# A change to a kernel

A Trainium2 kernel in raw Bass. Each change is traced through the code before it is run; then its result is given, and at the end why.

## The inputs

The reference program's inputs, by name, type and shape:

~~~text
x: float32 [64, 64, 512]
itok_B_0_7: int32 [64]
L0_cond_Wg: float32 [512, 2048]
L0_cond_Wu: float32 [512, 2048]
L0_cond_Wd: float32 [2048, 512]
L0_cond_Ag: float32 [8, 512, 16]
L0_cond_Bg: float32 [8, 16, 2048]
L0_cond_Au: float32 [8, 512, 16]
L0_cond_Bu: float32 [8, 16, 2048]
L0_cond_Ad: float32 [8, 2048, 16]
L0_cond_Bd: float32 [8, 16, 512]
L1_cond_weights: float32 [8, 64, 64]
~~~

## The kernel

This version passes the check below. Parts that the changes do not touch are left out, as marked.

~~~python
from contextlib import ExitStack
import concourse.bass as bass
from concourse import mybir
F32 = mybir.dt.float32
F32R = mybir.dt.float32r
I32 = mybir.dt.int32
ALU = mybir.AluOpType
ACT = mybir.ActivationFunctionType
P = 128
BATCH, SEQ, D, I = 64, 64, 512, 2048
ADAPTERS, RANK = 8, 16
CH = I // P
KT = D // P
GROUPS, GT, HALF = 4, 1024, 512
STEPS = GROUPS * CH
SLOTS = GT // SEQ
QUADS, QS = 4, 4
QT, QR = QS * SEQ, QS * RANK
LATE_T = 5
BLK = 2 * HALF
WB = 2 * P
PIECE = 2
PIECES = CH // PIECE
BC = 2 * WB
GATHER = SLOTS * 16
PAIRS, KC = 16, CH // 2
PPG = PAIRS // GROUPS
HD = D // 2
TR = 2 * RANK
WHI, AHI, WLO, ALO = 0, HD, HD + TR, 2 * HD + TR
WIDE, SLIM = 2 * HD + 2 * TR, 2 * HD
B11, B12, B21, B22, T1, T2, T3, NT4 = range(8)
A11, A12, A22, S1, S2, S3, S4 = range(7)
XOPS = (B11, T1, T2, B21, T3, B22, NT4)
X_ORDER = [(B11, B21, T1, T2, T3, B22, NT4)] + [XOPS] * (GROUPS - 1)
PRODUCTS = 7
H11, HS1, H22, HS2, H12, HS3, HS4 = range(PRODUCTS)
WD11, WDT1, WDN4, WDT2, WD21, WDT3, WD22 = range(PRODUCTS)
WD_ORDER = (WDT1, WD11, WDT2, WDN4, WD21, WDT3, WD22)
AD_SLOTS = (WD11, WDT1, WDN4, WD21)
AD_SLOT_AFTER = ((4, 5, 6, 6), (1, 2, 4, 5))
KIB4 = 4096
def cond_resid_kernel(nc, x, xg, idx, packed, wd, a_gu, b_gu, a_d, b_d, w1, slot_mask, tok_mask, eye, out):
    ctx = ExitStack()
    with ctx:
        def sem(name):
            return ctx.enter_context(nc.semaphore(name))
        slab = ctx.enter_context(nc.sbuf_tensor("slab", [P, 53208], F32))
        base = nc.sbuf_base - 53208 * 4
        def at(name, offset, shape, dt=F32):
            return nc.alloc_sbuf_tensor_at(name, shape, dt, offset=base + offset)
        xst = [at(f"xst{k}", k * KIB4, [P, BLK]) for k in range(8)]
        xo_hi = [at(f"xo_hi{k}", 32768 + k * 8192, [P, BLK], F32R) for k in range(7)]
        xo_lo = [at(f"xo_lo{k}", 32768 + k * 8192 + KIB4, [P, BLK], F32R) for k in range(7)]
        raw = [at(f"raw{i}", 90112 + i * KIB4, [P, 4 * WB]) for i in range(2)]
        wsum = at("wsum", 98304, [P, 4 * WB])
        w_hi = [at(f"w_hi{i}", 102400 + i * 14336, [P, 7 * WB], F32R) for i in range(2)]
        w_lo = [at(f"w_lo{i}", 102400 + i * 14336 + 7168, [P, 7 * WB], F32R) for i in range(2)]
        p1_s = at("p1_s", 131072, [P, HALF])
        p5_s = at("p5_s", 133120, [P, HALF])
        u2_s = at("u2_s", 135168, [P, HALF])
        v22 = at("v22", 137216, [P, HALF])
        h_f = [at(f"h_f{i}", 139264 + i * KIB4, [P, GT]) for i in range(2)]
        bq = [at(f"bq{i}", 147456 + i * 16384, [P, QUADS, PIECE, BC], F32R) for i in range(2)]
        t_st = [[at(f"t_st{u}{i}", 180224 + i * 8192 + u * KIB4, [P, GT], F32R) for i in range(2)] for u in range(2)]
        a_all = at("a_all", 196608, [P, ADAPTERS, KT * 2, RANK])
        aq = [at("aq", 200704, [P, KT * 2, RANK, QS])] + [at(f"aq{q}", 202752 + q * 2048, [P, KT * 2, RANK, QS])
                                                        for q in range(1, QUADS)]
        bq_raw = at("bq_raw", 139264, [P, QUADS, PIECE, WB])
        t_f = at("t_f", 202752, [P, QT])
# ... lines 71 to 105 left out
        ps = [ctx.enter_context(nc.psum_tensor(f"ps{i}", [P, 2 * D], F32)) for i in range(4)]
        RA = [ps[0][:, 0:D], ps[2][:, 0:D]]
        RB = [ps[0][:, D:2 * D], ps[2][:, D:2 * D]]
        RC = [ps[1][:, 0:D], ps[3][:, 0:D]]
        RD = ps[3][:, D:2 * D]
        RT = ps[1][:, D:2 * D]
        T_BANKS = [RT, RA[1], RB[1], RC[1]]
        h_dram = nc.dram_tensor("h_dram", (PAIRS, PRODUCTS, P, KC, P), F32, kind="Internal").ap()
        wd_dram = nc.dram_tensor("wd_dram", (2, P, KC, HD), F32, kind="Internal").ap()
        bd_dram = nc.dram_tensor("bd_dram", (ADAPTERS, 3, RANK, D), F32, kind="Internal").ap()
        w1_dram = nc.dram_tensor("w1_dram", (2, ADAPTERS, SEQ, SEQ), F32, kind="Internal").ap()
        b_dram = nc.dram_tensor("b_dram", (PIECES, ADAPTERS, RANK, PIECE * BC), F32, kind="Internal").ap()
        idx_in, a_in, const_in = sem("idx_in"), sem("a_in"), sem("const_in")
        x_in = [sem(f"x_in{k}") for k in range(4)]
        w_in = [sem(f"w_in{i}") for i in range(2)]
        b_in, b_stored, bq_raw_in = sem("b_in"), sem("b_stored"), [sem(f"bq_raw_in{i}") for i in range(2)]
        bq0_hi_done, bq0_lo_done = sem("bq0_hi_done"), sem("bq0_lo_done")
        bq_in = [sem(f"bq_in{i}") for i in range(4)]
        h_stored = [sem(f"h_stored{i}") for i in range(PRODUCTS)]
        hs1_done, hs2_done, hs3_done, hs4_done = sem("hs1_done"), sem("hs2_done"), sem("hs3_done"), sem("hs4_done")
        x_added = {k: sem(f"x_added_{n}") for k, n in ((T1, "t1"), (T2, "t2"), (T3, "t3"), (NT4, "nt4"))}
        t3_first = sem("t3_first")
        x_hi_done, x_lo_done = sem("x_hi_done"), sem("x_lo_done")
        w_added, w_hi_done, w_lo_done = sem("w_added"), sem("w_hi_done"), sem("w_lo_done")
        b_hi_done, b_lo_done = sem("b_hi_done"), sem("b_lo_done")
        a_gathered, t_done, t_masked = sem("a_gathered"), sem("t_done"), sem("t_masked")
        t_hi_done, t_lo_done = sem("t_hi_done"), sem("t_lo_done")
        p1_done, p2_done, p3_done, p4_done = sem("p1_done"), sem("p2_done"), sem("p3_done"), sem("p4_done")
        p5_done, p6_done, p7_done, l22_done = sem("p5_done"), sem("p6_done"), sem("p7_done"), sem("l22_done")
        p1_kept, p5_kept, u2_kept = sem("p1_kept"), sem("p5_kept"), sem("u2_kept")
        c11_done, u3_done, v22_done, c12_done = sem("c11_done"), sem("u3_done"), sem("v22_done"), sem("c12_done")
        silu1_done, silu2_done = sem("silu1_done"), sem("silu2_done")
        h1_done, h2_done = sem("h1_done"), sem("h2_done")
# ... lines 139 to 169 left out
        def number(eng, b):
            return eng.value_load(idx_i[0:1, b:b + 1], min_val=0, max_val=ADAPTERS - 1)
# ... lines 172 to 177 left out
        def x_turn(g, k):
            return 7 * g + X_ORDER[g].index(XOPS[k])
        def piece_of(g, k):
            return PIECES - 1 - k if g % 2 else k
        def chunk_of(s):
            g, c = divmod(s, CH)
            return piece_of(g, c // PIECE) * PIECE + c % PIECE
        def fresh(s):
            return s < STEPS and (s < CH or s % CH >= PIECE)
        def load_no(s):
            return s - PIECE * (s // CH)
        block = ctx.enter_context(nc.Block())
        @block.sync
        def _(sp):
            def load_w(s):
                n = load_no(s)
                if n >= 2:
                    sp.wait_ge(w_lo_done, 3 * (n - 2) + 1)
                    sp.wait_ge(w_added, 4 * (n - 1))
                sp.dma_start(raw[s % 2][:, :], packed[chunk_of(s)]).then_inc(w_in[s % 2], 16)
            def load_x(g):
                sp.wait_ge(x_lo_done, 7 * g)
# ... lines 200 to 374 left out
        def _(pool):
            def gather_a(g, q):
                if g:
                    pool.wait_ge(t_done, g * QUADS + q)
                for s in range(QS):
                    a = number(pool, g * SLOTS + q * QS + s)
                    pool.tensor_copy(aq[q if g == 0 else 0][:, :, :, s], a_all[:, bass.ds(a, 1), :, :].rearrange("p a k r -> p (a k) r"))\
                        .then_inc(a_gathered, 1)
            def load_b(i):
                if i:
                    pool.wait_ge(b_lo_done, i)
                pool.dma_start(b_raw[:, :, :], b_gu[(i + 1) % PIECES].rearrange("a r k c -> (a r) k c")).then_inc(b_in, 16)
# ... lines 387 to 391 left out
                pool.wait_ge(b_lo_done, i + 1)
                pool.dma_start(b_dram[(i + 1) % PIECES].rearrange("a r c -> (a r) c"),
                               b_hl[:, :, :].bitcast(F32).rearrange("p k c -> p (k c)")).then_inc(b_stored, 16)
            def bq0_lo(pair):
                q = slice(2 * pair, 2 * pair + 2)
                pool.wait_ge(bq0_hi_done, pair + 1)
                pool.tensor_tensor(bq[0][:, q, :, WB:2 * WB], bq_raw[:, q, :, :], bq[0][:, q, :, 0:WB].bitcast(F32),
                                   ALU.subtract).then_inc(bq0_lo_done, 1)
            def store_sum(s, op, tile, col):
                g, k = s // CH, chunk_of(s) // 2
                pool.dma_start(h_dram[PPG * g:PPG * (g + 1), op, :, k, :].rearrange("q p t -> p q t"),
# ... lines 403 to 460 left out
                    pool.wait_ge(y_done[j], p + 1)
                    pool.dma_start(out[p, :, j], xs[p % 3][:, j, :]).then_inc(y_stored[p % 3], 16)
            load_b(0)
            pool.wait_ge(x_in[B12], 16)
            pool.wait_ge(x_in[B22], 16)
            pool.tensor_tensor(xst[T3][:, :], xst[B22][:, :], xst[B12][:, :], ALU.subtract).then_inc(t3_first, 1)
            b_lo(0)
            store_b(0)
            pool.wait_ge(idx_in, 16)
            pool.wait_ge(a_in, 16)
            for q in range(QUADS):
                gather_a(0, q)
            load_b(1)
            for pair in range(2):
                bq0_lo(pair)
            for s in range(1, STEPS):
                g, c = divmod(s, CH)
                late = LATE_T if g == 0 else 0
# ... lines 479 to 481 left out
                    if s + 1 < PIECES:
                        load_b(s + 1)
                if g + 1 < GROUPS and 4 <= c - late < 8:
                    gather_a(g + 1, c - late - 4)
                if s == 2 * CH:
                    load_tables()
                if s == 2 * CH + 3:
# ... lines 489 to 509 left out
        def _(act):
            act.dma_start(idx_i[0:1, :], idx).then_inc(idx_in, 16)
            act.dma_start(xst[B21][:, :], xg[0, :, B21]).then_inc(x_in[B21], 16)
            act.dma_start(xst[B22][:, :], xg[0, :, B22]).then_inc(x_in[B22], 16)
            act.dma_start(a_all[:, :, :, :], a_gu).then_inc(a_in, 16)
            act.dma_start(smask[:, :], slot_mask).then_inc(const_in, 16)
            act.dma_start(tmask[:, :], tok_mask).then_inc(const_in, 16)
            act.dma_start(eye_f[:, :], eye).then_inc(const_in, 16)
            def hi(dst, src):
                return act.activation(dst, src, ACT.Copy)
            def x_hi(g, k):
                src = XOPS[k]
                if src < 4:
                    act.wait_ge(x_in[src], 16 * (g + 1))
                elif g == 0 and src == T3:
                    act.wait_ge(t3_first, 1)
                else:
                    act.wait_ge(x_added[src], g if src == T3 else g + 1)
                if g:
                    freed = (p1_done, p5_done, p6_done, p2_done, p7_done, p3_done, p4_done)[k]
                    act.wait_ge(freed, CH * g)
                hi(xo_hi[k][:, :], xst[src][:, :]).then_inc(x_hi_done, 1)
            def w_hi_raw(s):
                act.wait_ge(w_in[s % 2], 16 * (load_no(s) // 2 + 1))
                if s >= 2:
                    act.wait_ge(p4_done, s - 1)
                hi(w_hi[s % 2][:, 0:3 * WB], raw[s % 2][:, 0:3 * WB]).then_inc(w_hi_done, 1)
            def w_hi_sum(s, half):
                act.wait_ge(w_added, 4 * load_no(s) + 3 + half)
                a = half * 2 * WB
                hi(w_hi[s % 2][:, 3 * WB + a:5 * WB + a], wsum[:, a:a + 2 * WB]).then_inc(w_hi_done, 1)
            def b_hi(i):
                act.wait_ge(b_in, 16 * (i + 1))
                if i:
                    act.wait_ge(b_stored, 16 * i)
                hi(b_hl[:, :, 0:WB], b_raw[:, :, :]).then_inc(b_hi_done, 1)
            def bq0_hi(pair):
                q = slice(2 * pair, 2 * pair + 2)
                act.wait_ge(bq_raw_in[pair], 16 * SLOTS // 2)
                hi(bq[0][:, q, :, 0:WB], bq_raw[:, q, :, :]).then_inc(bq0_hi_done, 1)
            def t_hi(g, q):
                i = g * QUADS + q
                act.wait_ge(t_masked, i + 1)
                if g == 1 and q == 0:
                    act.wait_ge(b_stored, 16 * PIECES)
                if g == GROUPS - 1 and q == 0:
                    act.wait_ge(tab_stored, 16 * 5)
                cols = slice(q * QT, (q + 1) * QT)
                hi(t_st[0][g % 2][0:QR, cols], t_f[0:QR, :]).then_inc(t_hi_done, 1)
                hi(t_st[1][g % 2][QR:P, cols], t_f[QR:P, :]).then_inc(t_hi_done, 1)
            def keep_p1(s):
                act.wait_ge(p1_done, s + 1)
                if s:
                    act.wait_ge(h1_done, s)
                act.activation(p1_s[:, :], RA[s % 2], ACT.Copy).then_inc(p1_kept, 1)
            def keep_p5(s):
                act.wait_ge(p5_done, s + 1)
                if s:
                    act.wait_ge(u3_done, s)
                act.activation(p5_s[:, :], RC[s % 2], ACT.Copy).then_inc(p5_kept, 1)
            def keep_u2(s):
                act.wait_ge(p6_done, s + 1)
                if s:
                    act.wait_ge(h2_done, s)
                act.activation(u2_s[:, :], RA[s % 2], ACT.Copy).then_inc(u2_kept, 1)
            def silu_1(s):
                act.wait_ge(c11_done, s + 1)
                act.activation(p1_s[:, :], p1_s[:, :], ACT.Silu).then_inc(silu1_done, 1)
# ... lines 578 to 644 left out
            def clear_mix():
                act.wait_ge(mix_zero, 1)
                act.wait_ge(h1_done, STEPS)
                act.wait_ge(u3_done, STEPS)
                for i in range(2):
                    hi(mix_hi[i][:, :, :], zeros[:, :, :]).then_inc(mix_clear, 1)
                    hi(mix_lo[i][:, :, :], zeros[:, :, :]).then_inc(mix_clear, 1)
# ... lines 652 to 663 left out
            def x_first(op):
                x_hi(0, XOPS.index(op))
            x_first(B11)
            w_hi_raw(0)
            x_first(B21)
            b_hi(0)
            w_hi_sum(0, 0)
            keep_p1(0)
            x_first(T1)
            x_first(T2)
            w_hi_sum(0, 1)
            x_first(T3)
            x_first(B22)
            t_hi(0, 0)
            keep_p5(0)
            x_first(NT4)
            t_hi(0, 1)
            keep_u2(0)
            w_hi_raw(1)
            t_hi(0, 2)
            bq0_hi(0)
            w_hi_sum(1, 0)
            t_hi(0, 3)
            w_hi_sum(1, 1)
            bq0_hi(1)
            silu_1(0)
            silu_2(0)
            act.wait_ge(const_in, 48)
# ... lines 692 to 778 left out
        def _(dve):
            def lo(dst, src, hi):
                return dve.tensor_tensor(dst, src, hi.bitcast(F32), ALU.subtract)
            def x_add(g, k, half):
                dst, a, b, op = ((T3, B22, B12, ALU.subtract), (T1, B12, B11, ALU.subtract),
                                 (T2, B22, T1, ALU.subtract), (NT4, B21, T2, ALU.subtract))[k]
                for src in (a, b):
                    if src < 4:
                        dve.wait_ge(x_in[src], 16 * (g + 1))
                    else:
                        dve.wait_ge(x_added[src], g + 1)
                cols = slice(0, BLK) if half is None else slice(half * HALF, (half + 1) * HALF)
                m = dve.tensor_tensor(xst[dst][:, cols], xst[a][:, cols], xst[b][:, cols], op)
                if half != 0:
                    m.then_inc(x_added[dst], 1)
# ... lines 794 to 796 left out
            def w_add(s, k):
# ... lines 798 to 800 left out
                n = load_no(s)
                if k == 0:
                    dve.wait_ge(w_in[s % 2], 16 * (n // 2 + 1))
                    if n:
                        dve.wait_ge(w_hi_done, 3 * n)
                    dve.tensor_tensor(w[0], c[3], c[2], ALU.add).then_inc(w_added, 1)
                if k == 1:
                    dve.tensor_tensor(w[2], c[0], c[3], ALU.subtract).then_inc(w_added, 1)
                if k == 2:
                    dve.wait_ge(w_added, 4 * n + 1)
                    dve.tensor_tensor(w[1], w[0], c[0], ALU.subtract).then_inc(w_added, 1)
                if k == 3:
                    dve.wait_ge(w_added, 4 * n + 3)
                    dve.tensor_tensor(w[3], c[1], w[1], ALU.subtract).then_inc(w_added, 1)
            def w_lo_raw(s):
                dve.wait_ge(w_hi_done, 3 * load_no(s) + 1)
                lo(w_lo[s % 2][:, 0:3 * WB], raw[s % 2][:, 0:3 * WB], w_hi[s % 2][:, 0:3 * WB]).then_inc(w_lo_done, 1)
            def w_lo_sum(s, half):
                dve.wait_ge(w_hi_done, 3 * load_no(s) + 2 + half)
                a, b = half * 2 * WB, 3 * WB + half * 2 * WB
                lo(w_lo[s % 2][:, b:b + 2 * WB], wsum[:, a:a + 2 * WB], w_hi[s % 2][:, b:b + 2 * WB])\
                    .then_inc(w_lo_done, 1)
            def t_mask(g, q):
                i = g * QUADS + q
                dve.wait_ge(t_done, i + 1)
                if i:
                    dve.wait_ge(t_lo_done, 2 * i)
                bank = T_BANKS[q] if g == 0 else RT
                dve.tensor_tensor(t_f[:, :].rearrange("p (b t) -> p b t", t=SEQ),
                                  bank[:, 0:QT].rearrange("p (b t) -> p b t", t=SEQ),
                                  smask[:, :].unsqueeze(2).to_broadcast([P, QS, SEQ]), ALU.mult).then_inc(t_masked, 1)
            def t_lo(g, q):
                i = g * QUADS + q
                cols = slice(q * QT, (q + 1) * QT)
                gate, up = t_st[0][g % 2], t_st[1][g % 2]
                dve.wait_ge(t_hi_done, 2 * i + 1)
                lo(gate[QR:P, cols], t_f[0:QR, :], gate[0:QR, cols]).then_inc(t_lo_done, 1)
                dve.wait_ge(t_hi_done, 2 * i + 2)
                lo(up[0:QR, cols], t_f[QR:P, :], up[QR:P, cols]).then_inc(t_lo_done, 1)
            def make_c11(s):
                dve.wait_ge(p2_done, s + 1)
                dve.wait_ge(p1_kept, s + 1)
                dve.tensor_tensor(p1_s[:, :], RB[s % 2], p1_s[:, :], ALU.add).then_inc(c11_done, 1)
            def make_u3(s):
                dve.wait_ge(p7_done, s + 1)
                dve.wait_ge(p5_kept, s + 1)
                if s:
                    dve.wait_ge(h2_done, s)
                dve.tensor_tensor(v22[:, :], RA[s % 2], p5_s[:, :], ALU.add).then_inc(u3_done, 1)
            def make_c22(s):
                dve.wait_ge(l22_done, s + 1)
                dve.wait_ge(u3_done, s + 1)
                dve.tensor_tensor(v22[:, :], RD, v22[:, :], ALU.add).then_inc(v22_done, 1)
            def make_c12(s):
                dve.wait_ge(p3_done, s + 1)
                dve.wait_ge(u2_kept, s + 1)
                dve.tensor_tensor(u2_s[:, :], RC[s % 2], u2_s[:, :], ALU.add).then_inc(c12_done, 1)
            def make_h2(s):
                if s < 2:
# ... lines 860 to 1026 left out
            def x_first(op):
                x_lo(0, XOPS.index(op))
            x_first(B11)
            w_lo_raw(0)
            x_first(B21)
            for k in range(4):
                w_add(0, k)
            x_add(0, 1, None)
            w_lo_sum(0, 0)
            x_add(0, 2, None)
            x_first(T1)
            x_first(T2)
            w_lo_sum(0, 1)
            dve.wait_ge(const_in, 48)
            t_mask(0, 0)
            x_first(T3)
            t_lo(0, 0)
            x_add(0, 3, None)
            x_first(B22)
            t_mask(0, 1)
            x_first(NT4)
            t_lo(0, 1)
            for k in range(4):
                w_add(1, k)
            w_lo_raw(1)
            t_mask(0, 2)
            make_u3(0)
            t_lo(0, 2)
            w_lo_sum(1, 0)
            t_mask(0, 3)
            t_lo(0, 3)
            w_lo_sum(1, 1)
            make_c11(0)
            make_c22(0)
            make_c12(0)
            for s in range(1, STEPS - 1):
                g, c = divmod(s, CH)
                first, last = c == 0 and g > 0, c == CH - 1 and g + 1 < GROUPS
# ... lines 1065 to 1209 left out
        def _(pe):
            def prod(bank, s, w, k, start):
                a = w * WB
                for kk in range(2):
                    wc, xc = slice(a + kk * P, a + (kk + 1) * P), slice(kk * HALF, (kk + 1) * HALF)
                    st = w_hi[s % 2][:, wc], w_lo[s % 2][:, wc]
                    mv = xo_hi[k][:, xc], xo_lo[k][:, xc]
                    pe.matmul(bank, st[0], mv[0], start=start and kk == 0, stop=False, skip_group_check=True)
                    pe.matmul(bank, st[0], mv[1], start=False, stop=False, skip_group_check=True)
                    m = pe.matmul(bank, st[1], mv[0], start=False, stop=kk == 1, skip_group_check=True)
                return m
            def lora(bank, s, u, pair, start):
                g, c = divmod(s, CH)
                b = bq[(s // PIECE) % 2]
                for part in range(2):
                    for i in range(2):
                        q = pair * 2 + i
                        a = part * WB + u * P
                        m = pe.matmul(bank[:, i * QT:(i + 1) * QT], b[:, q, c % PIECE, a:a + P],
                                      t_st[u][g % 2][:, q * QT:(q + 1) * QT], start=start and part == i == 0,
                                      stop=part == i == 1, skip_group_check=True)
                return m
            def lora_a(g, q):
                i = g * QUADS + q
                pe.wait_ge(a_gathered, QS * (i + 1))
                if q == 0:
                    for k in range(4):
                        pe.wait_ge(x_in[k], 16 * (g + 1))
# ... lines 1238 to 1241 left out
                n = slice((q % 2) * QT, (q % 2 + 1) * QT)
                for k in range(KT):
                    src = xst[(B11, B12, B21, B22)[2 * (k // 2) + q // 2]][:, (k % 2) * HALF:(k % 2 + 1) * HALF]
                    m = pe.matmul(bank[:, 0:QT], a[:, k * 2:k * 2 + 2, :, :].rearrange("p u r s -> p (u r s)"),
                                  src[:, n], start=k == 0, stop=k == KT - 1)
                m.then_inc(t_done, 1)
            def step_0():
                def ready(op):
                    pe.wait_ge(x_lo_done, x_turn(0, XOPS.index(op)) + 1)
                pe.wait_ge(w_lo_done, 1)
                ready(B11)
                prod(RA[0], 0, A11, 0, True).then_inc(p1_done, 1)
                ready(B21)
                prod(RB[0], 0, A12, 3, True)
                lora_a(0, 0)
                lora_a(0, 1)
                pe.wait_ge(w_lo_done, 2)
                ready(T1)
                prod(RC[0], 0, S1, 1, True).then_inc(p5_done, 1)
                lora_a(0, 2)
                pe.wait_ge(p1_kept, 1)
                ready(T2)
                prod(RA[0], 0, S2, 2, False).then_inc(p6_done, 1)
                lora_a(0, 3)
                pe.wait_ge(u2_kept, 1)
                pe.wait_ge(w_lo_done, 3)
                ready(T3)
                prod(RA[0], 0, S3, 4, False).then_inc(p7_done, 1)
                pe.wait_ge(p5_kept, 1)
                ready(B22)
                prod(RC[0], 0, S4, 5, False)
                pe.wait_ge(u3_done, 1)
                ready(NT4)
                prod(RA[0], 0, A22, 6, False)
                pe.wait_ge(bq0_lo_done, 1)
                pe.wait_ge(t_lo_done, 4)
                lora(RB[0], 0, 0, 0, False).then_inc(p2_done, 1)
                lora(RA[0], 0, 1, 0, False).then_inc(p4_done, 1)
                pe.wait_ge(bq0_lo_done, 2)
                pe.wait_ge(t_lo_done, 2 * QUADS)
                lora(RD, 0, 1, 1, True).then_inc(l22_done, 1)
                lora(RC[0], 0, 0, 1, False).then_inc(p3_done, 1)
            def step(s):
                g, c = divmod(s, CH)
                par = s % 2
                new = c == 0
                n_w = load_no(s)
                pe.wait_ge(w_lo_done, 3 * n_w + 1)
                if new:
                    pe.wait_ge(x_lo_done, 7 * g + 1)
                if s == 1:
                    pe.wait_ge(t_masked, QUADS)
                if s >= 2:
                    pe.wait_ge(h1_done, s - 1)
                prod(RA[par], s, A11, 0, True).then_inc(p1_done, 1)
                pe.wait_ge(w_lo_done, 3 * n_w + 2)
                if new:
                    pe.wait_ge(x_lo_done, 7 * g + 2)
                if s >= 2:
                    pe.wait_ge(c12_done, s - 1)
                prod(RC[par], s, S1, 1, True).then_inc(p5_done, 1)
                if s % PIECE == 0:
# ... lines 1304 to 1306 left out
                    pe.wait_ge(t_lo_done, 2 * QUADS * (g + 1))
                pe.wait_ge(v22_done, s)
                lora(RD, s, 1, 1, True).then_inc(l22_done, 1)
                pe.wait_ge(p1_kept, s + 1)
                if new:
                    pe.wait_ge(x_lo_done, 7 * g + 3)
                prod(RA[par], s, S2, 2, False).then_inc(p6_done, 1)
# ... lines 1314 to 1316 left out
                    pe.wait_ge(x_lo_done, 7 * g + 4)
                prod(RB[par], s, A12, 3, True)
                lora(RB[par], s, 0, 0, False).then_inc(p2_done, 1)
                pe.wait_ge(u2_kept, s + 1)
                pe.wait_ge(w_lo_done, 3 * n_w + 3)
                if new:
                    pe.wait_ge(x_lo_done, 7 * g + 5)
                prod(RA[par], s, S3, 4, False).then_inc(p7_done, 1)
                pe.wait_ge(p5_kept, s + 1)
                if new:
                    pe.wait_ge(x_lo_done, 7 * g + 6)
                prod(RC[par], s, S4, 5, False)
                lora(RC[par], s, 0, 1, False).then_inc(p3_done, 1)
                pe.wait_ge(u3_done, s + 1)
                if new:
                    pe.wait_ge(x_lo_done, 7 * g + 7)
                prod(RA[par], s, A22, 6, False)
# ... lines 1334 to 1421 left out
def kernel(x, itok_B_0_7, L0_cond_Wg, L0_cond_Wu, L0_cond_Wd, L0_cond_Ag, L0_cond_Bg, L0_cond_Au,
# ... lines 1423 to 1431 left out
    def lora_a(a, n):
        return np.asarray(a).reshape(ADAPTERS, n, P, RANK).transpose(2, 0, 1, 3)
    def by_chunk(b):
        return np.asarray(b).reshape(ADAPTERS, RANK, PIECES, PIECE, P)
    arrays = {
# ... lines 1437 to 1440 left out
                                     quarter(L0_cond_Wu, 0)], axis=2)),
        "wd": ar(np.asarray(L0_cond_Wd).reshape(KC, 2, P, 2, HD).transpose(1, 3, 2, 0, 4).reshape(4, P, KC, HD)),
        "a_gu": ar(np.stack([lora_a(L0_cond_Ag, KT), lora_a(L0_cond_Au, KT)], axis=3)
                   .reshape(P, ADAPTERS, KT * 2, RANK)),
        "b_gu": ar(np.stack([by_chunk(L0_cond_Bg), by_chunk(L0_cond_Bu)], axis=4)
                   .transpose(2, 0, 1, 3, 4, 5).reshape(PIECES, ADAPTERS, RANK, PIECE, WB)),
        "a_d": ar(lora_a(L0_cond_Ad, CH).reshape(P, ADAPTERS, KC, 2, RANK).transpose(1, 0, 3, 2, 4)
# ... lines 1448 to 1455 left out
    args = [nc.dram_tensor(n, a.shape, mybir.dt.from_np(a.dtype), kind="ExternalInput").ap()
            for n, a in arrays.items()]
    out = nc.dram_tensor("y_out_dram", (PAIRS, P, 2, D), F32, kind="ExternalOutput").ap()
# ... lines 1459 to 1463 left out
~~~

## The check

Each version is built for the chip and then run in the instruction-level simulator with its race detector on. The run must end, and the outputs must be finite and agree with the reference within bounds. A version can fail by a data race, a semaphore race, a deadlock, NaN or inf, wrong values, a read of memory that it has not written, or a refusal by the build. The simulator fills memory that was never written with NaN and refuses most reads of bytes that still belong to an earlier tile.

## Change 1, to the kernel above

~~~diff
--- before.py
+++ after.py
@@ -32,7 +32,7 @@
 B11, B12, B21, B22, T1, T2, T3, NT4 = range(8)
 A11, A12, A22, S1, S2, S3, S4 = range(7)
 XOPS = (B11, T1, T2, B21, T3, B22, NT4)
-X_ORDER = [(B11, B21, T1, T2, T3, B22, NT4)] + [XOPS] * (GROUPS - 1)
+X_ORDER = [(B11, B21, B22, T1, T2, T3, NT4)] + [XOPS] * (GROUPS - 1)
 PRODUCTS = 7
 H11, HS1, H22, HS2, H12, HS3, HS4 = range(PRODUCTS)
 WD11, WDT1, WDN4, WDT2, WD21, WDT3, WD22 = range(PRODUCTS)
@@ -63,8 +63,7 @@
         h_f = [at(f"h_f{i}", 139264 + i * KIB4, [P, GT]) for i in range(2)]
         bq = [at(f"bq{i}", 147456 + i * 16384, [P, QUADS, PIECE, BC], F32R) for i in range(2)]
         t_st = [[at(f"t_st{u}{i}", 180224 + i * 8192 + u * KIB4, [P, GT], F32R) for i in range(2)] for u in range(2)]
-        a_all = at("a_all", 196608, [P, ADAPTERS, KT * 2, RANK])
-        aq = [at("aq", 200704, [P, KT * 2, RANK, QS])] + [at(f"aq{q}", 202752 + q * 2048, [P, KT * 2, RANK, QS])
+        aq = [at("aq", 200704, [P, QS, KT * 2, RANK])] + [at(f"aq{q}", 202752 + q * 2048, [P, QS, KT * 2, RANK])
                                                         for q in range(1, QUADS)]
         bq_raw = at("bq_raw", 139264, [P, QUADS, PIECE, WB])
         t_f = at("t_f", 202752, [P, QT])
@@ -115,7 +114,7 @@
         bd_dram = nc.dram_tensor("bd_dram", (ADAPTERS, 3, RANK, D), F32, kind="Internal").ap()
         w1_dram = nc.dram_tensor("w1_dram", (2, ADAPTERS, SEQ, SEQ), F32, kind="Internal").ap()
         b_dram = nc.dram_tensor("b_dram", (PIECES, ADAPTERS, RANK, PIECE * BC), F32, kind="Internal").ap()
-        idx_in, a_in, const_in = sem("idx_in"), sem("a_in"), sem("const_in")
+        idx_in, const_in = sem("idx_in"), sem("const_in")
         x_in = [sem(f"x_in{k}") for k in range(4)]
         w_in = [sem(f"w_in{i}") for i in range(2)]
         b_in, b_stored, bq_raw_in = sem("b_in"), sem("b_stored"), [sem(f"bq_raw_in{i}") for i in range(2)]
@@ -124,7 +123,7 @@
         h_stored = [sem(f"h_stored{i}") for i in range(PRODUCTS)]
         hs1_done, hs2_done, hs3_done, hs4_done = sem("hs1_done"), sem("hs2_done"), sem("hs3_done"), sem("hs4_done")
         x_added = {k: sem(f"x_added_{n}") for k, n in ((T1, "t1"), (T2, "t2"), (T3, "t3"), (NT4, "nt4"))}
-        t3_first = sem("t3_first")
+        b12_hi_done, b12_lo_done = sem("b12_hi_done"), sem("b12_lo_done")
         x_hi_done, x_lo_done = sem("x_hi_done"), sem("x_lo_done")
         w_added, w_hi_done, w_lo_done = sem("w_added"), sem("w_hi_done"), sem("w_lo_done")
         b_hi_done, b_lo_done = sem("b_hi_done"), sem("b_lo_done")
@@ -191,9 +190,11 @@
         def _(sp):
             def load_w(s):
                 n = load_no(s)
-                if n >= 2:
+                if n == 2:
+                    sp.wait_ge(w_lo_done, 3)
+                if n >= 3:
                     sp.wait_ge(w_lo_done, 3 * (n - 2) + 1)
-                    sp.wait_ge(w_added, 4 * (n - 1))
+                    sp.wait_ge(w_added, 4 * (n - 2))
                 sp.dma_start(raw[s % 2][:, :], packed[chunk_of(s)]).then_inc(w_in[s % 2], 16)
             def load_x(g):
                 sp.wait_ge(x_lo_done, 7 * g)
@@ -378,8 +379,8 @@
                     pool.wait_ge(t_done, g * QUADS + q)
                 for s in range(QS):
                     a = number(pool, g * SLOTS + q * QS + s)
-                    pool.tensor_copy(aq[q if g == 0 else 0][:, :, :, s], a_all[:, bass.ds(a, 1), :, :].rearrange("p a k r -> p (a k) r"))\
-                        .then_inc(a_gathered, 1)
+                    pool.dma_start(aq[q if g == 0 else 0][:, s, :, :].rearrange("p k r -> p (k r)"),
+                                   a_gu[bass.ds(a, 1)].rearrange("a p c -> (a p) c")).then_inc(a_gathered, 16)
             def load_b(i):
                 if i:
                     pool.wait_ge(b_lo_done, i)
@@ -392,11 +393,6 @@
                 pool.wait_ge(b_lo_done, i + 1)
                 pool.dma_start(b_dram[(i + 1) % PIECES].rearrange("a r c -> (a r) c"),
                                b_hl[:, :, :].bitcast(F32).rearrange("p k c -> p (k c)")).then_inc(b_stored, 16)
-            def bq0_lo(pair):
-                q = slice(2 * pair, 2 * pair + 2)
-                pool.wait_ge(bq0_hi_done, pair + 1)
-                pool.tensor_tensor(bq[0][:, q, :, WB:2 * WB], bq_raw[:, q, :, :], bq[0][:, q, :, 0:WB].bitcast(F32),
-                                   ALU.subtract).then_inc(bq0_lo_done, 1)
             def store_sum(s, op, tile, col):
                 g, k = s // CH, chunk_of(s) // 2
                 pool.dma_start(h_dram[PPG * g:PPG * (g + 1), op, :, k, :].rearrange("q p t -> p q t"),
@@ -461,18 +457,14 @@
                     pool.wait_ge(y_done[j], p + 1)
                     pool.dma_start(out[p, :, j], xs[p % 3][:, j, :]).then_inc(y_stored[p % 3], 16)
             load_b(0)
-            pool.wait_ge(x_in[B12], 16)
-            pool.wait_ge(x_in[B22], 16)
-            pool.tensor_tensor(xst[T3][:, :], xst[B22][:, :], xst[B12][:, :], ALU.subtract).then_inc(t3_first, 1)
+            pool.wait_ge(idx_in, 16)
+            for q in range(2):
+                gather_a(0, q)
             b_lo(0)
             store_b(0)
-            pool.wait_ge(idx_in, 16)
-            pool.wait_ge(a_in, 16)
-            for q in range(QUADS):
+            for q in range(2, QUADS):
                 gather_a(0, q)
             load_b(1)
-            for pair in range(2):
-                bq0_lo(pair)
             for s in range(1, STEPS):
                 g, c = divmod(s, CH)
                 late = LATE_T if g == 0 else 0
@@ -511,7 +503,6 @@
             act.dma_start(idx_i[0:1, :], idx).then_inc(idx_in, 16)
             act.dma_start(xst[B21][:, :], xg[0, :, B21]).then_inc(x_in[B21], 16)
             act.dma_start(xst[B22][:, :], xg[0, :, B22]).then_inc(x_in[B22], 16)
-            act.dma_start(a_all[:, :, :, :], a_gu).then_inc(a_in, 16)
             act.dma_start(smask[:, :], slot_mask).then_inc(const_in, 16)
             act.dma_start(tmask[:, :], tok_mask).then_inc(const_in, 16)
             act.dma_start(eye_f[:, :], eye).then_inc(const_in, 16)
@@ -521,10 +512,10 @@
                 src = XOPS[k]
                 if src < 4:
                     act.wait_ge(x_in[src], 16 * (g + 1))
-                elif g == 0 and src == T3:
-                    act.wait_ge(t3_first, 1)
                 else:
-                    act.wait_ge(x_added[src], g if src == T3 else g + 1)
+                    act.wait_ge(x_added[src], g + 1)
+                if g == 0 and src == NT4:
+                    act.wait_ge(p7_done, 1)
                 if g:
                     freed = (p1_done, p5_done, p6_done, p2_done, p7_done, p3_done, p4_done)[k]
                     act.wait_ge(freed, CH * g)
@@ -534,8 +525,15 @@
                 if s >= 2:
                     act.wait_ge(p4_done, s - 1)
                 hi(w_hi[s % 2][:, 0:3 * WB], raw[s % 2][:, 0:3 * WB]).then_inc(w_hi_done, 1)
+            def w_hi_first(part):
+                act.wait_ge(w_in[0], 16)
+                cols = (slice(0, WB), slice(WB, 3 * WB), slice(3 * WB, 4 * WB))[part]
+                hi(w_hi[0][:, cols], raw[0][:, cols]).then_inc(w_hi_done, 1)
+            def x_hi_b12():
+                act.wait_ge(x_in[B12], 16)
+                hi(xo_hi[6][:, :], xst[B12][:, :]).then_inc(b12_hi_done, 1)
             def w_hi_sum(s, half):
-                act.wait_ge(w_added, 4 * load_no(s) + 3 + half)
+                act.wait_ge(w_added, 4 * (load_no(s) - 1) + 3 + half)
                 a = half * 2 * WB
                 hi(w_hi[s % 2][:, 3 * WB + a:5 * WB + a], wsum[:, a:a + 2 * WB]).then_inc(w_hi_done, 1)
             def b_hi(i):
@@ -559,18 +557,16 @@
                 hi(t_st[1][g % 2][QR:P, cols], t_f[QR:P, :]).then_inc(t_hi_done, 1)
             def keep_p1(s):
                 act.wait_ge(p1_done, s + 1)
-                if s:
-                    act.wait_ge(h1_done, s)
+                act.wait_ge(h1_done, s)
                 act.activation(p1_s[:, :], RA[s % 2], ACT.Copy).then_inc(p1_kept, 1)
             def keep_p5(s):
                 act.wait_ge(p5_done, s + 1)
-                if s:
-                    act.wait_ge(u3_done, s)
+                if s >= 2:
+                    act.wait_ge(u3_done, s - 1)
                 act.activation(p5_s[:, :], RC[s % 2], ACT.Copy).then_inc(p5_kept, 1)
             def keep_u2(s):
                 act.wait_ge(p6_done, s + 1)
-                if s:
-                    act.wait_ge(h2_done, s)
+                act.wait_ge(h2_done, s)
                 act.activation(u2_s[:, :], RA[s % 2], ACT.Copy).then_inc(u2_kept, 1)
             def silu_1(s):
                 act.wait_ge(c11_done, s + 1)
@@ -645,7 +641,7 @@
             def clear_mix():
                 act.wait_ge(mix_zero, 1)
                 act.wait_ge(h1_done, STEPS)
-                act.wait_ge(u3_done, STEPS)
+                act.wait_ge(u3_done, STEPS - 1)
                 for i in range(2):
                     hi(mix_hi[i][:, :, :], zeros[:, :, :]).then_inc(mix_clear, 1)
                     hi(mix_lo[i][:, :, :], zeros[:, :, :]).then_inc(mix_clear, 1)
@@ -664,28 +660,26 @@
             def x_first(op):
                 x_hi(0, XOPS.index(op))
             x_first(B11)
-            w_hi_raw(0)
+            w_hi_first(0)
+            w_hi_first(1)
             x_first(B21)
+            w_hi_first(2)
+            x_hi_b12()
+            x_first(B22)
             b_hi(0)
-            w_hi_sum(0, 0)
-            keep_p1(0)
+            w_hi_raw(1)
             x_first(T1)
+            bq0_hi(0)
             x_first(T2)
-            w_hi_sum(0, 1)
+            t_hi(0, 0)
+            w_hi_sum(1, 0)
+            t_hi(0, 1)
+            bq0_hi(1)
+            t_hi(0, 2)
             x_first(T3)
-            x_first(B22)
-            t_hi(0, 0)
-            keep_p5(0)
+            w_hi_sum(1, 1)
+            t_hi(0, 3)
             x_first(NT4)
-            t_hi(0, 1)
-            keep_u2(0)
-            w_hi_raw(1)
-            t_hi(0, 2)
-            bq0_hi(0)
-            w_hi_sum(1, 0)
-            t_hi(0, 3)
-            w_hi_sum(1, 1)
-            bq0_hi(1)
             silu_1(0)
             silu_2(0)
             act.wait_ge(const_in, 48)
@@ -801,20 +795,39 @@
                 n = load_no(s)
                 if k == 0:
                     dve.wait_ge(w_in[s % 2], 16 * (n // 2 + 1))
-                    if n:
-                        dve.wait_ge(w_hi_done, 3 * n)
+                    dve.wait_ge(w_hi_done, 3 * n)
                     dve.tensor_tensor(w[0], c[3], c[2], ALU.add).then_inc(w_added, 1)
                 if k == 1:
                     dve.tensor_tensor(w[2], c[0], c[3], ALU.subtract).then_inc(w_added, 1)
                 if k == 2:
-                    dve.wait_ge(w_added, 4 * n + 1)
+                    dve.wait_ge(w_added, 4 * n - 3)
                     dve.tensor_tensor(w[1], w[0], c[0], ALU.subtract).then_inc(w_added, 1)
                 if k == 3:
-                    dve.wait_ge(w_added, 4 * n + 3)
+                    dve.wait_ge(w_added, 4 * n - 1)
                     dve.tensor_tensor(w[3], c[1], w[1], ALU.subtract).then_inc(w_added, 1)
             def w_lo_raw(s):
                 dve.wait_ge(w_hi_done, 3 * load_no(s) + 1)
                 lo(w_lo[s % 2][:, 0:3 * WB], raw[s % 2][:, 0:3 * WB], w_hi[s % 2][:, 0:3 * WB]).then_inc(w_lo_done, 1)
+            def w_lo_first(part):
+                dve.wait_ge(w_hi_done, part + 1)
+                cols = (slice(0, WB), slice(WB, 3 * WB), slice(3 * WB, 4 * WB))[part]
+                lo(w_lo[0][:, cols], raw[0][:, cols], w_hi[0][:, cols]).then_inc(w_lo_done, 1)
+            def x_lo_b12():
+                dve.wait_ge(b12_hi_done, 1)
+                lo(xo_lo[6][:, :], xst[B12][:, :], xo_hi[6][:, :]).then_inc(b12_lo_done, 1)
+            def bq0_lo(pair):
+                q = slice(2 * pair, 2 * pair + 2)
+                dve.wait_ge(bq0_hi_done, pair + 1)
+                lo(bq[0][:, q, :, WB:2 * WB], bq_raw[:, q, :, :], bq[0][:, q, :, 0:WB]).then_inc(bq0_lo_done, 1)
+            def keep_c11_first():
+                dve.wait_ge(p2_done, 1)
+                dve.tensor_copy(p1_s[:, :], RB[0]).then_inc(c11_done, 1)
+            def keep_c22_first():
+                dve.wait_ge(l22_done, 1)
+                dve.tensor_copy(v22[:, :], RD).then_inc(v22_done, 1)
+            def keep_c12_first():
+                dve.wait_ge(p3_done, 1)
+                dve.tensor_copy(u2_s[:, :], RC[0]).then_inc(c12_done, 1)
             def w_lo_sum(s, half):
                 dve.wait_ge(w_hi_done, 3 * load_no(s) + 2 + half)
                 a, b = half * 2 * WB, 3 * WB + half * 2 * WB
@@ -839,21 +852,20 @@
                 lo(up[0:QR, cols], t_f[QR:P, :], up[QR:P, cols]).then_inc(t_lo_done, 1)
             def make_c11(s):
                 dve.wait_ge(p2_done, s + 1)
-                dve.wait_ge(p1_kept, s + 1)
+                dve.wait_ge(p1_kept, s)
                 dve.tensor_tensor(p1_s[:, :], RB[s % 2], p1_s[:, :], ALU.add).then_inc(c11_done, 1)
             def make_u3(s):
                 dve.wait_ge(p7_done, s + 1)
-                dve.wait_ge(p5_kept, s + 1)
-                if s:
-                    dve.wait_ge(h2_done, s)
+                dve.wait_ge(p5_kept, s)
+                dve.wait_ge(h2_done, s)
                 dve.tensor_tensor(v22[:, :], RA[s % 2], p5_s[:, :], ALU.add).then_inc(u3_done, 1)
             def make_c22(s):
                 dve.wait_ge(l22_done, s + 1)
-                dve.wait_ge(u3_done, s + 1)
+                dve.wait_ge(u3_done, s)
                 dve.tensor_tensor(v22[:, :], RD, v22[:, :], ALU.add).then_inc(v22_done, 1)
             def make_c12(s):
                 dve.wait_ge(p3_done, s + 1)
-                dve.wait_ge(u2_kept, s + 1)
+                dve.wait_ge(u2_kept, s)
                 dve.tensor_tensor(u2_s[:, :], RC[s % 2], u2_s[:, :], ALU.add).then_inc(c12_done, 1)
             def make_h2(s):
                 if s < 2:
@@ -1027,38 +1039,39 @@
             def x_first(op):
                 x_lo(0, XOPS.index(op))
             x_first(B11)
-            w_lo_raw(0)
+            w_lo_first(0)
+            w_lo_first(1)
             x_first(B21)
-            for k in range(4):
-                w_add(0, k)
+            w_lo_first(2)
+            x_lo_b12()
+            x_first(B22)
             x_add(0, 1, None)
-            w_lo_sum(0, 0)
             x_add(0, 2, None)
-            x_first(T1)
-            x_first(T2)
-            w_lo_sum(0, 1)
-            dve.wait_ge(const_in, 48)
-            t_mask(0, 0)
-            x_first(T3)
-            t_lo(0, 0)
-            x_add(0, 3, None)
-            x_first(B22)
-            t_mask(0, 1)
-            x_first(NT4)
-            t_lo(0, 1)
             for k in range(4):
                 w_add(1, k)
             w_lo_raw(1)
+            x_first(T1)
+            bq0_lo(0)
+            dve.wait_ge(const_in, 48)
+            t_mask(0, 0)
+            x_first(T2)
+            t_lo(0, 0)
+            w_lo_sum(1, 0)
+            t_mask(0, 1)
+            x_add(0, 0, None)
+            t_lo(0, 1)
             t_mask(0, 2)
-            make_u3(0)
+            bq0_lo(1)
             t_lo(0, 2)
-            w_lo_sum(1, 0)
             t_mask(0, 3)
+            x_first(T3)
             t_lo(0, 3)
+            x_add(0, 3, None)
             w_lo_sum(1, 1)
-            make_c11(0)
-            make_c22(0)
-            make_c12(0)
+            keep_c11_first()
+            x_first(NT4)
+            keep_c22_first()
+            keep_c12_first()
             for s in range(1, STEPS - 1):
                 g, c = divmod(s, CH)
                 first, last = c == 0 and g > 0, c == CH - 1 and g + 1 < GROUPS
@@ -1231,7 +1244,7 @@
                 return m
             def lora_a(g, q):
                 i = g * QUADS + q
-                pe.wait_ge(a_gathered, QS * (i + 1))
+                pe.wait_ge(a_gathered, 16 * QS * (i + 1))
                 if q == 0:
                     for k in range(4):
                         pe.wait_ge(x_in[k], 16 * (g + 1))
@@ -1242,61 +1255,72 @@
                 n = slice((q % 2) * QT, (q % 2 + 1) * QT)
                 for k in range(KT):
                     src = xst[(B11, B12, B21, B22)[2 * (k // 2) + q // 2]][:, (k % 2) * HALF:(k % 2 + 1) * HALF]
-                    m = pe.matmul(bank[:, 0:QT], a[:, k * 2:k * 2 + 2, :, :].rearrange("p u r s -> p (u r s)"),
+                    m = pe.matmul(bank[:, 0:QT], a[:, :, k * 2:k * 2 + 2, :].rearrange("p s u r -> p u r s"),
                                   src[:, n], start=k == 0, stop=k == KT - 1)
                 m.then_inc(t_done, 1)
+            def ready(op):
+                pe.wait_ge(x_lo_done, x_turn(0, XOPS.index(op)) + 1)
+            def plain(bank, w, k, start, x_hi_sem, x_lo_sem, x_count, w_count):
+                wc = [slice(w * WB + kk * P, w * WB + (kk + 1) * P) for kk in range(2)]
+                xc = [slice(kk * HALF, (kk + 1) * HALF) for kk in range(2)]
+                pe.wait_ge(w_hi_done, w_count)
+                pe.wait_ge(x_hi_sem, x_count)
+                for kk in range(2):
+                    pe.matmul(bank, w_hi[0][:, wc[kk]], xo_hi[k][:, xc[kk]], start=start and kk == 0, stop=False,
+                              skip_group_check=True)
+                pe.wait_ge(x_lo_sem, x_count)
+                for kk in range(2):
+                    pe.matmul(bank, w_hi[0][:, wc[kk]], xo_lo[k][:, xc[kk]], start=False, stop=False, skip_group_check=True)
+                pe.wait_ge(w_lo_done, w_count)
+                for kk in range(2):
+                    m = pe.matmul(bank, w_lo[0][:, wc[kk]], xo_hi[k][:, xc[kk]], start=False, stop=kk == 1,
+                                  skip_group_check=True)
+                return m
             def step_0():
-                def ready(op):
-                    pe.wait_ge(x_lo_done, x_turn(0, XOPS.index(op)) + 1)
-                pe.wait_ge(w_lo_done, 1)
-                ready(B11)
-                prod(RA[0], 0, A11, 0, True).then_inc(p1_done, 1)
-                ready(B21)
-                prod(RB[0], 0, A12, 3, True)
+                a11, a12, a22, a21 = range(4)
+                plain(RB[0], a11, 0, True, x_hi_done, x_lo_done, 1, 1).then_inc(p1_done, 1)
+                plain(RB[0], a12, 3, False, x_hi_done, x_lo_done, 2, 2).then_inc(p5_done, 1)
+                plain(RA[0], a22, 3, True, x_hi_done, x_lo_done, 2, 2).then_inc(p6_done, 1)
+                plain(RA[0], a21, 0, False, x_hi_done, x_lo_done, 1, 3)
                 lora_a(0, 0)
+                plain(RC[0], a11, 6, True, b12_hi_done, b12_lo_done, 1, 1)
+                plain(RD, a21, 6, True, b12_hi_done, b12_lo_done, 1, 3).then_inc(p7_done, 1)
                 lora_a(0, 1)
-                pe.wait_ge(w_lo_done, 2)
-                ready(T1)
-                prod(RC[0], 0, S1, 1, True).then_inc(p5_done, 1)
+                plain(RC[0], a12, 5, False, x_hi_done, x_lo_done, 3, 2)
                 lora_a(0, 2)
-                pe.wait_ge(p1_kept, 1)
-                ready(T2)
-                prod(RA[0], 0, S2, 2, False).then_inc(p6_done, 1)
+                plain(RD, a22, 5, False, x_hi_done, x_lo_done, 3, 2)
                 lora_a(0, 3)
-                pe.wait_ge(u2_kept, 1)
-                pe.wait_ge(w_lo_done, 3)
-                ready(T3)
-                prod(RA[0], 0, S3, 4, False).then_inc(p7_done, 1)
-                pe.wait_ge(p5_kept, 1)
-                ready(B22)
-                prod(RC[0], 0, S4, 5, False)
-                pe.wait_ge(u3_done, 1)
-                ready(NT4)
-                prod(RA[0], 0, A22, 6, False)
                 pe.wait_ge(bq0_lo_done, 1)
                 pe.wait_ge(t_lo_done, 4)
                 lora(RB[0], 0, 0, 0, False).then_inc(p2_done, 1)
                 lora(RA[0], 0, 1, 0, False).then_inc(p4_done, 1)
+                first_product(1)
                 pe.wait_ge(bq0_lo_done, 2)
                 pe.wait_ge(t_lo_done, 2 * QUADS)
-                lora(RD, 0, 1, 1, True).then_inc(l22_done, 1)
+                lora(RD, 0, 1, 1, False).then_inc(l22_done, 1)
                 lora(RC[0], 0, 0, 1, False).then_inc(p3_done, 1)
+            def first_product(s):
+                g, c = divmod(s, CH)
+                pe.wait_ge(w_lo_done, 3 * load_no(s) + 1)
+                if c == 0:
+                    pe.wait_ge(x_lo_done, 7 * g + 1)
+                if s == 1:
+                    pe.wait_ge(t_masked, QUADS)
+                if s >= 2:
+                    pe.wait_ge(h1_done, s - 1)
+                prod(RA[s % 2], s, A11, 0, True).then_inc(p1_done, 1)
             def step(s):
                 g, c = divmod(s, CH)
                 par = s % 2
                 new = c == 0
                 n_w = load_no(s)
-                pe.wait_ge(w_lo_done, 3 * n_w + 1)
-                if new:
-                    pe.wait_ge(x_lo_done, 7 * g + 1)
-                if s == 1:
-                    pe.wait_ge(t_masked, QUADS)
-                if s >= 2:
-                    pe.wait_ge(h1_done, s - 1)
-                prod(RA[par], s, A11, 0, True).then_inc(p1_done, 1)
+                if s > 1:
+                    first_product(s)
                 pe.wait_ge(w_lo_done, 3 * n_w + 2)
                 if new:
                     pe.wait_ge(x_lo_done, 7 * g + 2)
+                if s == 1:
+                    ready(T1)
                 if s >= 2:
                     pe.wait_ge(c12_done, s - 1)
                 prod(RC[par], s, S1, 1, True).then_inc(p5_done, 1)
@@ -1307,7 +1331,9 @@
                     pe.wait_ge(t_lo_done, 2 * QUADS * (g + 1))
                 pe.wait_ge(v22_done, s)
                 lora(RD, s, 1, 1, True).then_inc(l22_done, 1)
-                pe.wait_ge(p1_kept, s + 1)
+                pe.wait_ge(p1_kept, s)
+                if s == 1:
+                    ready(T2)
                 if new:
                     pe.wait_ge(x_lo_done, 7 * g + 3)
                 prod(RA[par], s, S2, 2, False).then_inc(p6_done, 1)
@@ -1317,17 +1343,21 @@
                     pe.wait_ge(x_lo_done, 7 * g + 4)
                 prod(RB[par], s, A12, 3, True)
                 lora(RB[par], s, 0, 0, False).then_inc(p2_done, 1)
-                pe.wait_ge(u2_kept, s + 1)
+                pe.wait_ge(u2_kept, s)
                 pe.wait_ge(w_lo_done, 3 * n_w + 3)
+                if s == 1:
+                    ready(T3)
                 if new:
                     pe.wait_ge(x_lo_done, 7 * g + 5)
                 prod(RA[par], s, S3, 4, False).then_inc(p7_done, 1)
-                pe.wait_ge(p5_kept, s + 1)
+                pe.wait_ge(p5_kept, s)
                 if new:
                     pe.wait_ge(x_lo_done, 7 * g + 6)
                 prod(RC[par], s, S4, 5, False)
                 lora(RC[par], s, 0, 1, False).then_inc(p3_done, 1)
-                pe.wait_ge(u3_done, s + 1)
+                pe.wait_ge(u3_done, s)
+                if s == 1:
+                    ready(NT4)
                 if new:
                     pe.wait_ge(x_lo_done, 7 * g + 7)
                 prod(RA[par], s, A22, 6, False)
@@ -1441,7 +1471,7 @@
                                      quarter(L0_cond_Wu, 0)], axis=2)),
         "wd": ar(np.asarray(L0_cond_Wd).reshape(KC, 2, P, 2, HD).transpose(1, 3, 2, 0, 4).reshape(4, P, KC, HD)),
         "a_gu": ar(np.stack([lora_a(L0_cond_Ag, KT), lora_a(L0_cond_Au, KT)], axis=3)
-                   .reshape(P, ADAPTERS, KT * 2, RANK)),
+                   .reshape(P, ADAPTERS, KT * 2 * RANK).transpose(1, 0, 2)),
         "b_gu": ar(np.stack([by_chunk(L0_cond_Bg), by_chunk(L0_cond_Bu)], axis=4)
                    .transpose(2, 0, 1, 3, 4, 5).reshape(PIECES, ADAPTERS, RANK, PIECE, WB)),
         "a_d": ar(lora_a(L0_cond_Ad, CH).reshape(P, ADAPTERS, KC, 2, RANK).transpose(1, 0, 3, 2, 4)
~~~

### Trace

1. The hunks in order.
- `X_ORDER[0]` becomes B11, B21, B22, T1, T2, T3, NT4.
- `a_all` goes. `aq` becomes `[P, QS, KT*2, RANK]` at the same offsets, and `a_in` goes.
- `t3_first` goes. `b12_hi_done` and `b12_lo_done` arrive.
- `load_w`: n == 2 waits `w_lo_done` 3, and n >= 3 uses `w_added` 4(n-2).
- `gather_a`: a Pool copy becomes a Pool `dma_start` from `a_gu`, with `a_gathered` +16.
- Pool loses `bq0_lo` and the T3 subtraction. Its prologue issues gathers 0 and 1, then `b_lo` and `store_b`, then gathers 2 and 3.
- ACT: `x_hi` counts for T3 and a `p7_done` wait for NT4; new `w_hi_first` and `x_hi_b12`; shifted counts in `w_hi_sum`, `keep_p5` and `clear_mix`; new prologue.
- DVE: shifted `w_add` and `make_*` counts; new `w_lo_first`, `x_lo_b12`, `bq0_lo` and `keep_c*_first`; new prologue.
- PE: `lora_a` waits 16·QS·(i+1) and takes a permuted stationary view. Step 0 becomes eight plain products on RA, RB, RC, RD. `first_product` is split out, and `step` waits for s counts.
- Host: `a_gu` is laid out adapter, partition, 128 values.

2. `X_ORDER`. ACT issues B11, B21, b12 (own semaphore), B22, T1, T2, T3, NT4, and DVE does the same. `x_turn(0, XOPS.index(B22))` is 2, so its count is 3, which is what `plain(RC[0], a12, 5, ..., 3, 2)` waits for. Closed by that argument.

3. Space. `aq[0]` spans 200704 to 202752 (4·8·16·4 = 2048 bytes). `t_f` takes 1024 bytes from 202752, and `aq[1]` starts at 204800. `aq[3]` ends at 210944, inside 212832. No overlap among these.

4. `load_w`. raw[0] is read by `w_hi_first` and `w_lo_first`. The third lo brings `w_lo_done` to 3, which n = 2 waits for. For n = 3, raw[1] is read by `w_lo_raw(1)` (count 4 = 3·1+1) and by `w_add(1, ·)`, ending at `w_added` 4 = 4(3-2). Both reads are closed.

5. `w_added` after its origin moves. For n = 1, k = 2 waits 4·1-3 = 1 and k = 3 waits 3. `w_hi_sum(1,0)` waits 3 and half 1 waits 4. In the middle, n = 10: 36 increments stand before it, and k = 2 waits 37. `w_hi_done` reaches 3 after step 0's parts, then 4, 5, 6 for s = 1, as `w_lo_raw` and `w_lo_sum` expect.

6. Arithmetic of step 0. `w[0] = c[3] + c[2]` and `w[2] = c[0] - c[3]` are S1 and a difference of A11 with A21, so raw columns 3WB:4WB hold A21. RB gets A11·B11 + A12·B21, RA gets A22·B21 + A21·B11, RC gets A11·B12 + A12·B22, and RD gets A21·B12 + A22·B22. Each bank's first product has start true and later ones false. `lora(RD, ..., False)` keeps the sum. The four targets match c11, c21, c12, c22.

7. Does NT4 overwrite xo[6] while B12's parts are still read? `x_hi` waits `p7_done` 1, which sits on `plain(RD[...], a21, 6)`. The RC product with operand 6 precedes it on PE. The PE had also waited `b12_lo_done`, so DVE's read of xo_hi[6] is finished. Closed.

8. PSUM reuse. `T_BANKS` uses RT, RA[1], RB[1] and RC[1], none a target of step 0. `first_product(1)` writes RA[1] after `t_masked` 4. RD and RC[1] are different halves of ps[3], each one 2 KiB bank.

9. Shifted keep counts. `keep_p1(1)` waits `h1_done` 1 and makes `p1_kept` 1, and `make_c11(1)` waits 1. `make_u3(1)` waits `p7_done` 2 and `h2_done` 1 and is the first u3, so `make_c22(1)` waits 1. `keep_p5(2)` waits `u3_done` 1. The last, s = 63, gives `u3_done` 63 = STEPS-1, the new `clear_mix` count.

10. Deadlock in the prologues? PE lora_a(0,0) needs only inputs, gathers and weights 1 to 3. `t_mask(0,0)` follows T1 and bq0_lo(0) on DVE, and ACT issues T1 and bq0_hi(0) before `t_hi(0,0)`. `keep_c11_first` needs `p2_done`, hence `t_lo` 4 and bq0_lo(0), both earlier on DVE. PE's `first_product(1)` needs `w_lo_done` 4, also earlier. ACT's NT4 needs only `p7_done`. No cycle in the printed lines.

11. The stationary view. `"p s u r -> p u r s"` has steps 16, 1, 128 with counts 2, 16, 4. That is three dims beside the partition, and column order is again u, r, s. Whether the builder takes the unflattened shape is not printed; the ISA's pattern is 4-D.

12. `gather_a`. Source `a_gu[a]` is [128, 128] and the destination is aq[q][:, s] of 128 contiguous values per partition. Shapes agree. `if g:` means group 0 has no wait on `t_done`, so Pool issues q = 0 and q = 1 back to back: eight DMAs, each adding 16 to the same `a_gathered`, with nothing between them but register loads. After `b_lo(0)` and `store_b(0)`, eight more follow.

13. Does the PE's wait identify its own four DMAs? lora_a(0,0) waits `a_gathered` 64. With eight in flight the total can reach 128. A value of 64 can be made of, say, 15 engine increments from each of the first four (60) plus four early ones from the q = 1 gathers. The Trainium skill's DMA page says that a DMA posts its increments per engine as each finishes, that completion is not FIFO per issuing engine, and that two DMAs in flight on one semaphore let a wait for the earlier pass on the later's increments. Nothing makes gather q = 1 wait for q = 0, as `pool.wait_ge(idx_in, 16)` is the only wait before both.

14. Does Pool's later order rescue it? The q = 1 wait of 128 has the same exposure to q = 2 and q = 3, since `b_lo(0)` and `store_b(0)` wait on nothing from the gathers. Only the fourth wait, 256, covers everything issued. In groups 1 to 3, `pool.wait_ge(t_done, g * QUADS + q)` puts each gather after the matching previous lora_a, so four are in flight against an exact count. The fault is confined to group 0. The older Pool `tensor_copy` increments were engine completions and did not have this property. Elsewhere the kernel splits semaphores where batches overlap, such as `bq_raw_in` per pair, each waited at its full total.

15. Weighing. The wait at 64 in lora_a(0,0) can be met by different increments, with the read of `aq[0]` behind it. It is met early, at the first `lora_a`, and depends only on printed lines. The consequent stale read is the same fault seen at the data. The stationary view is the lesser doubt. The forecast is a semaphore race on `a_gathered`.

Verdict before the run: it fails with a semaphore race (chance of passing: 17 in 100).

### Result

The version was refused by the build.

~~~text
AssertionError: matmul: the stationary operand (lhsT) lowers to [[512, 128], [1, 32], [128, 4]], which must be a [K, M] pattern with exactly one free dimension (got 3 dims including the partition dim); slice or rearrange lhsT so its free dims merge (the compiler back end: "RHS AP can only have one free dimension")
  line 1222, in cond_resid_kernel: @block.tensor
  line 1401, in _: step_0()
  line 1285, in step_0: lora_a(0, 0)
  line 1258, in lora_a: m = pe.matmul(bank[:, 0:QT], a[:, :, k * 2:k * 2 + 2, :].rearrange("p s u r -> p u r s"),
~~~

## Trying a fix

The message's pattern is the stationary view in `lora_a(0, 0)`: 128 partitions at step 512, then u and r merged as `[1, 32]`, then s as `[128, 4]`. The change made `aq` `[P, QS, KT * 2, RANK]`, so one slot lies 128 elements from the next; column order u, r, s cannot merge there, and `matmul` takes one free dimension in its stationary operand. Step 11 left this open. A repair must supply 128 evenly spaced columns in that order. Changing the order instead would also need matching rows in `smask` and `bq`, whose set-up is likely in left-out lines. So the gathered rows land in a stage and are permuted into the former `aq` layout. The stage needs its own exact wait, since eight DMAs sharing `a_gathered` have the race of steps 13 and 14.

~~~diff
--- before.py
+++ after.py
@@ -64,5 +64,6 @@
         bq = [at(f"bq{i}", 147456 + i * 16384, [P, QUADS, PIECE, BC], F32R) for i in range(2)]
         t_st = [[at(f"t_st{u}{i}", 180224 + i * 8192 + u * KIB4, [P, GT], F32R) for i in range(2)] for u in range(2)]
-        aq = [at("aq", 200704, [P, QS, KT * 2, RANK])] + [at(f"aq{q}", 202752 + q * 2048, [P, QS, KT * 2, RANK])
+        a_stage = at("a_stage", 196608, [P, QS, KT * 2, RANK])
+        aq = [at("aq", 200704, [P, KT * 2, RANK, QS])] + [at(f"aq{q}", 202752 + q * 2048, [P, KT * 2, RANK, QS])
                                                         for q in range(1, QUADS)]
         bq_raw = at("bq_raw", 139264, [P, QUADS, PIECE, WB])
@@ -115,5 +116,5 @@
         w1_dram = nc.dram_tensor("w1_dram", (2, ADAPTERS, SEQ, SEQ), F32, kind="Internal").ap()
         b_dram = nc.dram_tensor("b_dram", (PIECES, ADAPTERS, RANK, PIECE * BC), F32, kind="Internal").ap()
-        idx_in, const_in = sem("idx_in"), sem("const_in")
+        idx_in, a_in, const_in = sem("idx_in"), sem("a_in"), sem("const_in")
         x_in = [sem(f"x_in{k}") for k in range(4)]
         w_in = [sem(f"w_in{i}") for i in range(2)]
@@ -378,8 +379,14 @@
                 if g:
                     pool.wait_ge(t_done, g * QUADS + q)
+                i = g * QUADS + q
+                if i:
+                    pool.wait_ge(a_gathered, QS * i)
                 for s in range(QS):
                     a = number(pool, g * SLOTS + q * QS + s)
-                    pool.dma_start(aq[q if g == 0 else 0][:, s, :, :].rearrange("p k r -> p (k r)"),
-                                   a_gu[bass.ds(a, 1)].rearrange("a p c -> (a p) c")).then_inc(a_gathered, 16)
+                    pool.dma_start(a_stage[:, s, :, :].rearrange("p k r -> p (k r)"),
+                                   a_gu[bass.ds(a, 1)].rearrange("a p c -> (a p) c")).then_inc(a_in, 16)
+                pool.wait_ge(a_in, 16 * QS * (i + 1))
+                for s in range(QS):
+                    pool.tensor_copy(aq[q if g == 0 else 0][:, :, :, s], a_stage[:, s, :, :]).then_inc(a_gathered, 1)
             def load_b(i):
                 if i:
@@ -1245,5 +1252,5 @@
             def lora_a(g, q):
                 i = g * QUADS + q
-                pe.wait_ge(a_gathered, 16 * QS * (i + 1))
+                pe.wait_ge(a_gathered, QS * (i + 1))
                 if q == 0:
                     for k in range(4):
@@ -1256,5 +1263,5 @@
                 for k in range(KT):
                     src = xst[(B11, B12, B21, B22)[2 * (k // 2) + q // 2]][:, (k % 2) * HALF:(k % 2 + 1) * HALF]
-                    m = pe.matmul(bank[:, 0:QT], a[:, :, k * 2:k * 2 + 2, :].rearrange("p s u r -> p u r s"),
+                    m = pe.matmul(bank[:, 0:QT], a[:, k * 2:k * 2 + 2, :, :].rearrange("p u r s -> p (u r s)"),
                                   src[:, n], start=k == 0, stop=k == KT - 1)
                 m.then_inc(t_done, 1)
~~~

The view is 128 contiguous columns again. Pool waits for all four DMAs before copying, and for all earlier copies before refilling the stage, so both counts are exact. `a_stage` takes 2048 bytes of the 4096 that `a_all` held. A gather DMA waits for nothing that follows it, so no cycle arises. The remaining risk is a second fault in the reordered prologues or shifted counts, which no run has reached, and left-out lines that reuse the stage's bytes. Chance of passing: 77 in 100.

The patched version passed the check.

The run confirms that the restored layout gives the stationary operand its one free dimension and that the staged counts hold in the simulator; the patched version was not run on a chip. The patch cures the fault. It gives up the direct landing in `aq` and brings Pool copies back; in group 0, where up to sixteen gather DMAs could be in flight, they now go out four at a time, and Pool waits for each batch before `b_lo(0)` or the next gathers. The new `a_in` counts were not tested alone. A printed ACT line loads `smask` from `slot_mask`; that left-out lines build `slot_mask` and load `bq_raw` was a guess. Another column order would also have to suit the printed `t_hi` and `t_lo`, which take the gate rows from `0:QR` and the up rows from `QR:P`.

## Why change 1 failed

The deciding rule comes from the message of the build: the stationary operand must be a [K, M] pattern with exactly one free dimension, and a permutation alone does not supply one. Before change 1 the Pool `tensor_copy` protected these lines: it wrote each adapter into `aq[...][:, :, :, s]`, so that the sliced view covered 2·16·4 adjacent elements and flattened.

On a chip. The build refuses this version, so no program exists and nothing reaches a chip.

The trace in hindsight. Step 11 reached the deciding operand and let it go. It listed steps 16, 1, 128 but did not merge them, and rested on "the ISA's pattern is 4-D", a general operand layout that does not settle the stationary operand's own limit. It called the builder's answer not printed, and step 15 ranked the view as "the lesser doubt". The diff shows the clue: the old line flattened with `"p u r s -> p (u r s)"`, and the new one drops the parentheses. Step 10 has a small slip that does not bear on the result: ACT's NT4 also waits for `x_added[NT4]`, which DVE's `x_add(0, 3, None)` supplies before its own `x_first(NT4)`, so it adds no cycle.

Steps 12 to 15 describe another fault, in the shared count of `a_gathered`. The refusal stops the build before any simulation, so that race could not be the first failure, and no run tested it. The patched version does not have it: each batch of four DMAs is waited for in full on `a_in` before its copies and before the next batch is issued.

To carry over. When a change reorders the layout behind a matmul's stationary operand, write the sliced view as [step, count] pairs, merge what is adjacent, and check that one free dimension is left. A flattening `rearrange` replaced by a mere permutation is one sign to look for.
